# A change to a kernel

A Trainium2 kernel in raw Bass. Each change is traced through the code before it is run; then its result is given, and at the end why.

## The inputs

From the reference program:

~~~python
kernel_name = 'mk_macaron_d1_jaxref_r8_0da64a'
_drawn_inputs = setup_inputs
def setup_inputs(seed: int=0):
    np.random.seed(seed)
    _w = jnp.asarray
    def _L0_attn_setup():
        import jax, jax.numpy as jnp
        import numpy as np
        BATCH, SEQ, D_EMBED, N_HEADS, D_HEAD = (1, 256, 128, 16, 64)
        MASK_VAL = 10000000000.0
        key = jax.random.key(seed)
        ks = jax.random.split(key, 5)
        s = 1.0 / np.sqrt(D_EMBED).astype(np.float32)
        return {'x': jax.random.normal(ks[0], (BATCH, SEQ, D_EMBED), jnp.float32), 'W_Q': jax.random.normal(ks[1], (N_HEADS, D_HEAD, D_EMBED), jnp.float32) * s, 'W_K': jax.random.normal(ks[2], (N_HEADS, D_HEAD, D_EMBED), jnp.float32) * s, 'W_V': jax.random.normal(ks[3], (N_HEADS, D_HEAD, D_EMBED), jnp.float32) * s, 'W_O': jax.random.normal(ks[4], (N_HEADS, D_EMBED, D_HEAD), jnp.float32) * s}
    _L0_attn_in = _L0_attn_setup()
    def _L0_ffn_setup():
        import jax, jax.numpy as jnp
        import numpy as np
        NEG_INF = jnp.float32(-1000000000.0)
        def _router(x, Wr, br, top_k=2):
            logits = jnp.einsum('bsd,de->bse', x, Wr) + br
            _, top_idx = jax.lax.top_k(logits, top_k)
            num_experts = logits.shape[-1]
            mask = jnp.any(top_idx[..., None] == jnp.arange(num_experts), axis=-2)
            sparse_logits = jnp.where(mask, logits, NEG_INF)
            weights = jax.nn.softmax(sparse_logits, axis=-1)
            return (weights, top_idx, mask)
        key = jax.random.key(seed)
        ks = jax.random.split(key, 8)
        B, S, D, E, H = (4, 256, 128, 8, 512)
        sd = 1.0 / np.sqrt(D)
        sh = 1.0 / np.sqrt(H)
        x = jax.random.normal(ks[0], (B, S, D), dtype=jnp.float32)
        Wr = jax.random.normal(ks[1], (D, E), dtype=jnp.float32) * sd
        br = jnp.zeros((E,), dtype=jnp.float32)
        W1 = jax.random.normal(ks[2], (E, D, H), dtype=jnp.float32) * sd
        b1 = jnp.zeros((E, H), dtype=jnp.float32)
        W2 = jax.random.normal(ks[3], (E, H, D), dtype=jnp.float32) * sh
        b2 = jnp.zeros((E, D), dtype=jnp.float32)
        return {'x': x, 'Wr': Wr, 'br': br, 'W1': W1, 'b1': b1, 'W2': W2, 'b2': b2}
    _L0_ffn_in = _L0_ffn_setup()
    _d = {'L0_attn_x': _L0_attn_in['x'], 'L0_attn_W_Q': _L0_attn_in['W_Q'], 'L0_attn_W_K': _L0_attn_in['W_K'], 'L0_attn_W_V': _L0_attn_in['W_V'], 'L0_attn_W_O': _L0_attn_in['W_O'], 'L0_ffn_Wr': _L0_ffn_in['Wr'], 'L0_ffn_br': _L0_ffn_in['br'], 'L0_ffn_W1': _L0_ffn_in['W1'], 'L0_ffn_b1': _L0_ffn_in['b1'], 'L0_ffn_W2': _L0_ffn_in['W2'], 'L0_ffn_b2': _L0_ffn_in['b2']}
    _x0 = _d['L0_attn_x']
    _d['L0_attn_x'] = jax.random.normal(jax.random.fold_in(jax.random.key(seed), 1), (8, 512, 128), dtype=_x0.dtype)
    del _x0
    return _d
def setup_inputs(seed=0):
    import zlib
    import numpy as np
    out = dict(_drawn_inputs(seed))
    spreads = {'L0_ffn_br': (0.0, 0.1), 'L0_ffn_b1': (0.0, 0.1), 'L0_ffn_b2': (0.0, 0.1)}
    factors = {}
    for name, (base, spread) in spreads.items():
        noise = np.random.default_rng([zlib.crc32(name.encode()), seed]).standard_normal(out[name].shape)
        drawn = base * np.exp(spread * noise) if base else spread * noise
        out[name] = jnp.asarray(drawn.astype(out[name].dtype))
    for name, factor in factors.items():
        out[name] = (out[name] * factor).astype(out[name].dtype)
    return out
~~~

## The kernel

This version passes the check below. Parts that the changes do not touch are left out, as marked.

~~~python
import concourse.bass as bass
from concourse import mybir
from contextlib import ExitStack
def macaron_block_kernel(
    nc: bass.Bass,
    x: bass.AP,
    w_q: bass.AP,
    w_k: bass.AP,
    w_v: bass.AP,
    w_o: bass.AP,
    w_r: bass.AP,
    b_r: bass.AP,
# ... lines 13 to 17 left out
):
# ... lines 19 to 24 left out
    AX = mybir.AxisListType
    P = 128
    BATCH, SEQ, D = x.shape
    HEADS, DH, _ = w_q.shape
    TOKENS = BATCH * SEQ
    TILES = TOKENS // P
    QT = SEQ // P
    PAIRS = HEADS // 2
    STEPS = BATCH * PAIRS
    EXPERTS, _, HIDDEN = w_1.shape
    CHUNKS = HIDDEN // P
    TOP = 2
# ... lines 37 to 39 left out
    R = 2
    TS = R * P
    ROW = D + 16
    TOK, BEST, GATE1, STEP = range(D, D + 4)
# ... lines 44 to 46 left out
    UNITS = [(0, range(0, 1)), (0, range(1, 3)), (0, range(3, 5)), (0, range(5, BATCH)), *((1, range(b, b + 1)) for b in range(BATCH))]
    U1 = 4
    TABLES = [[(0, full_tiles(3), range(0, 3)), (full_tiles(3), full_tiles(5), range(3, 5)), (full_tiles(5), NT, range(5, BATCH))],
              [(0, full_tiles(6), range(0, 6)), (full_tiles(6), full_tiles(7), range(6, 7)), (full_tiles(7), NT, range(7, BATCH))]]
    TURNS = [(TABLES[0][2][0],), ()]
# ... lines 52 to 63 left out
    with ctx:
        def sb(name, shape, dt=fp32):
            return ctx.enter_context(nc.sbuf_tensor(name, shape, dt))
        def sem(name):
            return ctx.enter_context(nc.semaphore(name))
        ident = sb("ident", [P, P])
# ... lines 70 to 72 left out
        ones = sb("ones", [P, P])
# ... lines 74 to 79 left out
        wr_sb = sb("wr_sb", [D, EXPERTS])
        br_bc = sb("br_bc", [P, EXPERTS])
# ... lines 82 to 93 left out
        xs = sb("xs", [P, TILES, D])
        lot = Lots("arena", 11776)
        xr0 = lot(TILES * ROW).rearrange("p (t d) -> p t d", t=TILES)
# ... lines 97 to 100 left out
        P_COL = [0, P, 3 * P, 6 * P]
# ... lines 102 to 129 left out
        half_var = sb("half_var", [P, TILES])
        rstd = sb("rstd", [P, TILES])
        shift = sb("shift", [P, TILES])
# ... lines 133 to 152 stand in the diff
        place_f = sb("place_f", [P, 2])
        own = sb("own", [P, EXPERTS])
        own_row = sb("own_row", [P, EXPERTS])
# ... lines 156 to 190 left out
        x_slots = [nc.dram_tensor(f"x_slots{f}", [SPARE + TS, ROW], fp32).ap() for f in range(2)]
# ... lines 192 to 195 left out
        psum = ctx.enter_context(nc.psum_tensor("psum", [P, 8, 512], fp32))
        bank = [psum[:, i, :] for i in range(8)]
        x_loaded = [sem(f"x_loaded{u}") for u in range(U1)]
# ... lines 199 to 205 stand in the diff
        chain = sem("chain")
        norm_ready = sem("norm_ready")
        xr_ready = sem("xr_ready")
        xrt_ps = sem("xrt_ps")
        xt_taken = sem("xt_taken")
        logits_ps = sem("logits_ps")
        logits_taken = sem("logits_taken")
        delta_ready = sem("delta_ready")
        exp_delta = sem("exp_delta")
        counts_ready = sem("counts_ready")
        places_ps = sem("places_ps")
        places_taken = sem("places_taken")
        routed = sem("routed")
# ... lines 219 to 222 left out
        order_ps = sem("order_ps")
        hits_ready = sem("hits_ready")
        facts_ps = sem("facts_ps")
        tabled = sem("tabled")
# ... lines 227 to 235 left out
        up_ps = sem("up_ps")
# ... lines 237 to 271 left out
        def wait(engine, semaphore, value):
            if value > 0:
                engine.wait_ge(semaphore, value)
        S_USES, PT_USES, PT_ACT, PT_DVE, V_PAIRS = 3, 5, 3, 2, 4
        def number_of(engine, table, n, most_it_can_be):
            _, values = nc.values_load_multi_w_load_instructions(
# ... lines 278 to 286 left out
        def tables(f, t):
            return f * len(TABLES[0]) + t + 1
        def stored(n):
            return 16 * (n // YRING + 1)
        def last_in_place(j, tiles):
            return [n for n in range(tiles) if n % YRING == j][-1]
        def batch_rows(rows, b):
            return rows[b * SEQ:(b + 1) * SEQ, :].rearrange("(t p) d -> p t d", p=P)
# ... lines 295 to 300 stand in the diff
        SCATTERED = 16 * TOP * QT
        def pair_cols(i):
            return slice(i % PAIRS * P, (i % PAIRS + 1) * P)
        LONG, SHORT, SIDES = bank[0:2], bank[2:4], bank[4:6]
        RING_A, RING_B, RING_C, O_BANK = bank[4:8]
# ... lines 306 to 311 stand in the diff
            both = (SIDES, SIDES, SHORT, LONG)[t]
            col = 2 * P if t == 0 else 0
            return both[h][:, col:col + (t + 1) * P]
# ... lines 315 to 333 left out
        def _(sp):
            def blank_rows(f, row):
                rows = x_slots[f][bass.ds(row, TS), :].rearrange("(p r) d -> p (r d)", r=R)
# ... lines 337 to 349 left out
            def blank_ends(f, first, experts):
                _, values = nc.values_load_multi_w_load_instructions(
# ... lines 352 to 420 left out
                    fetch_results(n - FETCH_AT)
            for b in range(NT - FETCH_AT, BATCH):
                fetch_results(b)
# ... lines 424 to 435 stand in the diff
            for rows in (xr0, *xr1):
                pool.memset(rows[:, :, STEP + 1:ROW], 0.0)
# ... lines 438 to 447 stand in the diff
            for f in range(2):
# ... lines 449 to 457 stand in the diff
            pool.iota(behind[:, :, :], pattern=[[TS, NT], [1, R]], base=TOKENS, channel_multiplier=R,
                      allow_small_or_imprecise_dtypes=True).then_inc(const_ready, 1)
            pool.wait_ge(const_ready, 2)
            pool.tensor_scalar(behind[:, :, :], behind[:, :, :], 1.0 / TOKENS, None, ALU.mult)
            pool.tensor_scalar(slot_no[:, :], slot_no[:, :], 0.5, None, ALU.add)
            pool.affine_select(out=causal[:, SEQ - P:SEQ], in_=causal[:, SEQ - P:SEQ], compare_op=ALU.is_ge, fill=MASKED, base=0,
                               pattern=[[-1, P]], channel_multiplier=1).then_inc(const_ready, 1)
            def put(u, k, t, done):
                f = UNITS[u][0]
                at_tile = unit_tiles(u).start + t
                pool.indirect_dma_start(
                    out=x_slots[f][:, :], out_offset=bass.IndirectOffsetOnAxis(ap=slot[f][:, k, at_tile:at_tile + 1], axis=0),
                    in_=rows_of(u)[:, t, :], in_offset=None).then_inc(done, 16)
            def join(b):
                pool.wait_ge(ya_loaded[b % 2], SCATTERED * (b // 2 + 1))
                batch = xs[:, b * QT:(b + 1) * QT, :]
                pool.tensor_tensor(batch, batch, xa[b % 2], ALU.add).then_inc(first_added, 1)
                pool.wait_ge(first_added, b)
                pool.tensor_tensor(batch, batch, xc[b % 2], ALU.add).then_inc(joined, 1)
            def all_stored(tiles):
                for j in range(YRING):
                    pool.wait_ge(y_stored[j], stored(last_in_place(j, tiles)))
# ... lines 480 to 484 left out
            def put_results(n):
                pool.wait_ge(y_ready, NT + n + 1)
                for r in range(R):
# ... lines 488 to 528 stand in the diff
                all_stored(tiles)
                pool.wait_ge(found, b + 1)
                for t in range(QT):
                    if b == 0:
                        pool.wait_ge(up_ps, 2 * tiles + 3 + t * 3 // 2)
                    for k in range(TOP):
                        fetch(b, t, k, tiles)
            for i in range(STEPS):
# ... lines 537 to 540 left out
                if s < QT and b + 2 < BATCH:
                    if s == 0:
                        pool.wait_ge(xat_ps, b + 1)
                        wait(pool, joined, b + 1)
# ... lines 545 to 571 left out
        def _(act):
# ... lines 573 to 575 left out
            def normalise(g):
                for t in range(g * QT, (g + 1) * QT):
                    ins = act.activation(xr0[:, t, 0:D], xs[:, t, :], ACT.Identity, bias=shift[:, t:t + 1], scale=rstd[:, t:t + 1])
                ins.then_inc(xr_ready, 1)
            def take_rows(g, source):
                act.wait_ge(xrt_ps, g + 1)
                wait(act, logits_ps, g - 1)
                act.activation(xt[g % 2][:, :], source, ACT.Copy).then_inc(xt_taken, 1)
            def take_gates(u):
                act.wait_ge(delta_ready, u + 1)
                width = unit_tiles(u).stop - unit_tiles(u).start
                act.activation(e_delta[:, 0:width], delta[:, 0:width], ACT.Exp).then_inc(exp_delta, 1)
            def take_weights(n):
                act.wait_ge(wt_ps, n + 1)
                cols = slice(n % 2 * 512, (n % 2 + 1) * 512)
                dst = (wq_hi, wk_hi, wv_hi, wo_t)[n // 2]
                act.activation(dst[:, cols], WT_BANKS[n % 3], ACT.Copy, scale=SCALE if n < 2 else 1.0).then_inc(wt_hi_ready, 1)
# ... lines 593 to 692 left out
                high_x(1, 1)
                high_w(1, 2)
            def normalise_unit(u):
# ... lines 696 to 716 stand in the diff
            attention()
            experts(1)
            for b in range(BATCH):
                act.wait_ge(combined, b + 1)
                act.dma_start(batch_rows(out_rows, b), xs[:, b * QT:(b + 1) * QT, :]).then_inc(out_stored, 16)
        @block.vector
        def _(dve):
            chained = [0]
            def mark(ins):
                chained[0] += 1
                ins.then_inc(chain, 1)
                return chained[0]
            def after(step):
                dve.wait_ge(chain, step)
            def link(ins):
                after(mark(ins))
            def go_on(work, steps=1):
                for n, _ in enumerate(work):
                    if n + 1 == steps:
                        return
            def finish(work):
                for _ in work:
                    pass
# ... lines 740 to 788 left out
            def normalise(tokens, dst, col, ready):
                for n in range(tokens.shape[1]):
                    ins = dve.tensor_scalar(dst[:, n, 0:D], tokens[:, n, :], mean[:, col + n:col + n + 1],
                                            rstd[:, col + n:col + n + 1], ALU.subtract, ALU.mult)
                    if n % QT == QT - 1:
                        ins.then_inc(ready, 1)
                    yield
            def width(u):
                return unit_tiles(u).stop - unit_tiles(u).start
            def wide(per_token, u):
                return per_token.rearrange("p (t o) -> p t o", o=1).broadcast_to([P, width(u), EXPERTS])
            def per_expert(row, u):
# ... lines 801 to 841 stand in the diff
                rows = rows_of(u)
                ahead = next_row[f][:, :]
                dve.wait_ge(places_ps, u + 1)
# ... lines 845 to 847 left out
                dve.tensor_tensor(ahead, ahead, source[:, w * EXPERTS:(w + 1) * EXPERTS], ALU.add).then_inc(places_taken, 1)
                yield
                dve.wait_ge(places_taken, u + 1)
# ... lines 851 to 860 left out
                    after(step)
                both = [P, TOP, w, EXPERTS]
                step = mark(dve.tensor_tensor(at[:, :, 0:w, :], hot[:, :, 0:w, :],
# ... lines 864 to 886 stand in the diff
                step = mark(dve.tensor_tensor(own_row[:, :], own[:, :], ahead[:, :], ALU.mult))
                yield
                after(step)
                step = mark(dve.tensor_reduce(own_end[:, :], own_row[:, :], AX.X, ALU.add))
# ... lines 891 to 898 left out
                else:
# ... lines 900 to 903 left out
                    dve.tensor_scalar(key_diag[:, :], ident[:, :], key[:, 0:1], None, ALU.mult).then_inc(key_ready, 1)
# ... lines 905 to 919 left out
            def order_tiles(f, t, source):
                n0, n1, _ = TABLES[f][t]
# ... lines 922 to 939 left out
            def write_table(f, t, source):
                n0, n1, _ = TABLES[f][t]
# ... lines 942 to 986 left out
            def split_weights(n):
                cols = slice(n % 2 * 512, (n % 2 + 1) * 512)
                hi, lo = ((wq_hi, wq_lo), (wk_hi, wk_lo), (wv_hi, wv_lo))[n // 2]
                dve.wait_ge(wt_hi_ready, n + 1)
                dve.scalar_tensor_tensor(out=lo[:, cols], in0=WT_BANKS[n % 3], scalar=SCALE if n < 2 else 1.0,
                                         in1=hi[:, cols].bitcast(fp32), op0=ALU.mult, op1=ALU.subtract,
                                         ).then_inc(wt_lo_ready, 1)
# ... lines 994 to 1004 left out
            def take_row(f, n, work=()):
# ... lines 1006 to 1024 left out
                ins = dve.tensor_tensor(gate[n % 4][:, :], share[:, :], row[:, :, GATE1], ALU.add)
# ... lines 1026 to 1041 left out
            def take_y(f, n, work=()):
                c = f * NT + n
                dve.wait_ge(y_ps, c + 1)
                dve.wait_ge(chain, b2_done[f, n])
                for r in range(R):
                    if r > 0:
                        go_on(work)
                    ins = dve.scalar_tensor_tensor(out=y_sb[n % YRING][:, r, :], in0=Y_BANKS[n % 2][:, r * D:(r + 1) * D],
                                                   scalar=gate[n % 4][:, r:r + 1], in1=b2g[f][n % 4][:, r, :],
                                                   op0=ALU.mult, op1=ALU.add)
                ins.then_inc(y_ready, 1)
            def split_for_attention(b):
                dve.wait_ge(xn_hi_ready, b + 1)
                dve.tensor_tensor(xn_lo[b % 2][:, :], RING_A, xn_hi[b % 2][:, :].bitcast(fp32),
                                  ALU.subtract).then_inc(xn_lo_ready, 1)
            def experts(f):
# ... lines 1058 to 1064 left out
                for n in range(f, NT):
                    turning = n + 1 in TURNS[f]
                    pace = 3 if f == 0 and n >= NT - 5 else 1
                    combining = f == 1 and n >= COMBINE_AT
# ... lines 1069 to 1087 stand in the diff
                        finish(work)
                    if f == 0 and n == NT - 4:
                        work = first_norm()
                    if f == 1 and n == 2:
# ... lines 1092 to 1111 left out
                    if f == 1 and n == 14:
                        finish(write_table(1, 2, AUX[:, 2 * P:]))
                    if f == 1 and n == COMBINE_AT:
                        work = chain_of(combine(0), combine(1))
                    if turning:
# ... lines 1117 to 1139 stand in the diff
                        go_on(work, pace)
                    go_on(among)
                    if n + 2 < NT and n + 2 not in TURNS[f]:
# ... lines 1143 to 1149 left out
            def split_q(i):
                dve.wait_ge(q_hi_ready, i + 1)
                dve.tensor_tensor(q_lo[i % 2][:, :], Q_BANK, q_hi[i % 2][:, :].bitcast(fp32), ALU.subtract).then_inc(qk_lo_ready, 1)
            def split_k(i):
                dve.wait_ge(k_hi_ready, i + 1)
                dve.tensor_tensor(k_lo[i % 2][:, :], K_BANK, k_hi[i % 2][:, :].bitcast(fp32), ALU.subtract).then_inc(qk_lo_ready, 1)
# ... lines 1156 to 1189 left out
            def combine(b):
                for k in range(TOP):
                    dve.wait_ge(ye_loaded[b], 16 * TOP)
                    ins = dve.tensor_tensor(batch_of(b), batch_of(b), ye[b][k], ALU.add)
# ... lines 1194 to 1293 left out
            def unit_moments(u):
                cols = unit_tiles(u)
                yield from moments(cols)
                dve.scalar_tensor_tensor(out=shift[:, cols], in0=mean[:, cols], scalar=-1.0, in1=rstd[:, cols],
                                         op0=ALU.mult, op1=ALU.mult).then_inc(norm_ready, 1)
                yield
            def unit_measures(u):
                dve.wait_ge(x_loaded[u], 16)
                yield from measure(xs[:, unit_tiles(u), :], unit_tiles(u).start)
            def name_tiles():
                dve.tensor_scalar(its_expert[:, 0:1], number[:, :], EXPERTS - 1, None, ALU.bitwise_and)
                link(dve.tensor_scalar(its_expert[:, 1:2], number[:, :], 3, None, ALU.logical_shift_right))
                dve.tensor_copy(number_f[:, :], number[:, :])
                link(dve.tensor_copy(place_f[:, :], its_expert[:, :]))
                dve.tensor_scalar(own[:, :], own_row[:, :], place_f[:, 0:1], None, ALU.is_equal)
                dve.tensor_scalar(facts[:, 1:2], place_f[:, 0:1], -1.0, float(EXPERTS), ALU.mult, ALU.add)
                dve.tensor_scalar(begins[:, :], place_f[:, 0:1], float(REGION), None, ALU.mult)
# ... lines 1311 to 1342 stand in the diff
            experts(1)
            for b in range(2, BATCH):
                finish(combine(b))
# ... lines 1346 to 1361 stand in the diff
                wide = w * EXPERTS
                pe.matmul(dst[:, 0:wide], before_bf[:, :], count_bf[:, 0:wide], start=True, stop=False)
                for t in range(1, w):
                    pe.matmul(dst[:, t * EXPERTS:wide], ones_bf[:, :], count_bf[:, 0:wide - t * EXPERTS],
# ... lines 1366 to 1369 left out
                ins.then_inc(places_ps, 1)
            def spread_keys(t, dst):
                pe.wait_ge(key_ready, t + 1)
                pe.matmul(dst[:, 0:P], ones[:, :], key_diag[:, :], start=True, stop=True).then_inc(keys_ps, 1)
            def order_tiles(f, t, dst):
                pe.wait_ge(there_ready, tables(f, t))
                ahead, of = (later_bf[:, :], ones_bf[:, 0:1]) if f else (before_bf[:, :], there_bf[:, :])
                pe.matmul(dst[:, 0:1], ahead, of, start=True, stop=True).then_inc(order_ps, 1)
            def list_tiles(f, t, dst):
                pe.wait_ge(hits_ready, tables(f, t))
                pe.matmul(dst[:, 8:8 + 3 * NT], ones[:, :], hits[:, :, :].rearrange("p i n -> p (i n)"), start=True, stop=True).then_inc(facts_ps, 1)
            def prepare_bias():
                rows = EXPERTS * CHUNKS
                pe.transpose(bank[5][:, 0:rows], b1_nat, ident[0:rows, 0:rows]).then_inc(bias_ps, 1)
            def prepare_weights(n):
                pe.wait_ge(w_loaded, 64)
                wait(pe, wt_hi_ready, n - 2)
                wait(pe, wt_lo_ready, min(n - 2, 6))
                for a in range(4):
                    j = 4 * (n % 2) + a
                    rows = (wq_nat, wk_nat, wv_nat)[n // 2][:, j, :] if n < 6 else wo_nat[:, 2 * j:2 * j + 2, :].rearrange("e a h -> e (a h)")
                    ins = pe.transpose(WT_BANKS[n % 3][:, a * P:(a + 1) * P], rows, ident[:, :])
                ins.then_inc(wt_ps, 1)
# ... lines 1393 to 1426 left out
            def know(f, n):
                if starts_table(f, n):
                    pe.wait_ge(tabled, tables(f, table_of(f, n)))
# ... lines 1430 to 1435 left out
            def experts(f):
                if f == 0:
                    transpose_x(f, 0)
                    know(f, 0)
                for n in range(f, NT):
# ... lines 1441 to 1467 stand in the diff
                        list_tiles(1, 1, AUX[:, 2 * P:])
                    if f == 1 and n == 4:
                        pe.wait_ge(tabled, tables(1, 1))
# ... lines 1471 to 1473 left out
                    if f == 1 and n == 8:
                        pe.wait_ge(logits_taken, U1 + 8)
# ... lines 1476 to 1493 left out
            def project_v(c, ring):
# ... lines 1495 to 1498 left out
                rows = slice(c % QT * P, (c % QT + 1) * P)
# ... lines 1500 to 1566 left out
            def attention():
# ... lines 1568 to 1619 left out
                transposes(STEPS - 1)
                project_out(STEPS - 2)
                spread_keys(1, AUX)
# ... lines 1623 to 1654 stand in the diff
            pe.wait_ge(w2_loaded, 32)
            experts(0)
            attention()
# ... lines 1658 to 1678 left out
~~~

## The check

Each version is built for the chip and then run in the instruction-level simulator with its race detector on. The run must end, and the outputs must be finite and agree with the reference within bounds. A version can fail by a data race, a semaphore race, a deadlock, NaN or inf, wrong values, a read of memory that it has not written, or a refusal by the build. The simulator fills memory that was never written with NaN and refuses most reads of bytes that still belong to an earlier tile.

## Change 1, to the kernel above

~~~diff
--- before.py
+++ after.py
@@ -133,20 +133,22 @@
         ln_t = sb("ln_t", [P, TILES])
         xt = [sb(f"xt{i}", [D, SEQ]) for i in range(2)]
         tok = sb("tok", [P, TILES], i32)
-        rank = sb("rank", [P, EXPERTS])
         WIDE = max(len(batches) for _, batches in UNITS) * QT
-        logit, cand, eq, place = (sb(n, [P, WIDE, EXPERTS]) for n in ("logit", "cand", "eq", "place"))
+        logit, raw, top, place = (sb(n, [P, WIDE, EXPERTS]) for n in ("logit", "raw", "top", "place"))
+        top_no = sb("top_no", [P, WIDE, EXPERTS], mybir.dt.uint32)
+        assert EXPERTS == 8
+        expert_no = sb("expert_no", [P, EXPERTS])
+        wr_centred = sb("wr_centred", [D, EXPERTS])
         hot = sb("hot", [P, TOP, WIDE, EXPERTS])
         at = sb("at", [P, TOP, WIDE, EXPERTS])
         count_bf = sb("count_bf", [P, WIDE * EXPERTS], bf16)
-        most, key2, delta, e_delta, gate0 = (sb(n, [P, WIDE]) for n in ("most", "key2", "delta", "e_delta", "gate0"))
-        at_row = sb("at_row", [P, TOP, WIDE])
+        delta, e_delta, gate0 = (sb(n, [P, WIDE]) for n in ("delta", "e_delta", "gate0"))
         slot = [sb(f"slot{f}", [P, TOP, TILES], i32) for f in range(2)]
         REGION = TOKENS + TS
         SPARE = EXPERTS * REGION
         assert TOKENS // TS * EXPERTS == P
         next_row = [sb(f"next_row{f}", [P, EXPERTS]) for f in range(2)]
-        reached = sb("reached", [P, EXPERTS])
+        reached = [sb(f"reached{t}", [P, EXPERTS]) for t in range(2)]
         tile_no = sb("tile_no", [P, NT])
         number = sb("number", [P, 1], i32)
         its_expert = sb("its_expert", [P, 2], i32)
@@ -199,7 +201,10 @@
         router_w_loaded = sem("router_w_loaded")
         w_loaded = sem("w_loaded")
         w2_loaded = sem("w2_loaded")
+        ident_zero, ident_ready = sem("ident_zero"), sem("ident_ready")
         const_ready = sem("const_ready")
+        numbered = sem("numbered")
+        centre_ps, centred = sem("centre_ps"), sem("centred")
         zeros_ready = sem("zeros_ready")
         wt_ps, wt_hi_ready, wt_lo_ready = sem("wt_ps"), sem("wt_hi_ready"), sem("wt_lo_ready")
         bias_ps, bias_ready = sem("bias_ps"), sem("bias_ready")
@@ -295,6 +300,8 @@
         def unit_tiles(u):
             batches = UNITS[u][1]
             return slice(batches[0] * QT, (batches[-1] + 1) * QT)
+        def first_unit(g):
+            return [g in batches for _, batches in UNITS[:U1]].index(True)
         def rows_of(u):
             f, batches = UNITS[u]
             return xr1[batches[0] % 2] if f else xr0[:, unit_tiles(u), :]
@@ -306,6 +313,7 @@
         Q_BANK, K_BANK = bank[2:4]
         XT_BANK, AUX = bank[2], bank[3]
         WT_BANKS = [bank[0], bank[1], bank[2]]
+        LOGIT_BANKS = [bank[5], bank[0], bank[1], bank[5]]
         H_BANKS = [(bank[0], bank[1]), (bank[4], bank[5])]
         Y_BANKS = [bank[6], bank[7]]
         def score_tile(t, h):
@@ -424,12 +432,18 @@
             sp.wait_ge(out_stored, 16 * BATCH)
         @block.gpsimd
         def _(pool):
+            pool.memset(ident[:, :], 0.0).then_inc(ident_zero, 1)
+            pool.memset(ones[:, :], 1.0)
+            pool.wait_ge(ident_zero, 1)
+            pool.affine_select(out=ident[:, :], in_=ident[:, :], compare_op=ALU.not_equal, fill=1.0, base=0,
+                               pattern=[[-1, P]], channel_multiplier=1).then_inc(ident_ready, 1)
+            pool.iota(number[:, :], pattern=[[0, 1]], base=0, channel_multiplier=1)
+            pool.iota(own_row[:, :], pattern=[[1, EXPERTS]], base=0, channel_multiplier=0,
+                      allow_small_or_imprecise_dtypes=True).then_inc(numbered, 1)
             pool.memset(blank[:, :], 0.0)
-            pool.memset(ident[:, :], 0.0)
             pool.memset(causal[:, :], 0.0)
             pool.memset(before_bf[:, :], 1.0)
             pool.memset(ones_bf[:, :], 1.0)
-            pool.memset(ones[:, :], 1.0)
             for f in range(2):
                 pool.memset(todo[f][:, :], 1.0)
             pool.memset(batches_ahead[:, :], 0.0)
@@ -438,10 +452,8 @@
             pool.memset(hits[:, :, :], 0.0).then_inc(const_ready, 1)
             pool.wait_ge(const_ready, 1)
             pool.memset(blank[:, :].rearrange("p (r d) -> p r d", r=R)[:, :, BEST], -1.0).then_inc(zeros_ready, 1)
-            pool.affine_select(out=ident[:, :], in_=ident[:, :], compare_op=ALU.not_equal, fill=1.0, base=0,
-                               pattern=[[-1, P]], channel_multiplier=1)
             pool.iota(tok[:, :], pattern=[[P, TILES]], base=0, channel_multiplier=1)
-            pool.iota(rank[:, :], pattern=[[-1, EXPERTS]], base=EXPERTS, channel_multiplier=0,
+            pool.iota(expert_no[:, :], pattern=[[1, EXPERTS]], base=0, channel_multiplier=0,
                       allow_small_or_imprecise_dtypes=True)
             pool.affine_select(out=before_bf[:, :], in_=before_bf[:, :], compare_op=ALU.is_gt, fill=0.0, base=0,
                                pattern=[[1, P]], channel_multiplier=-1)
@@ -449,9 +461,6 @@
                 pool.iota(next_row[f][:, :], pattern=[[REGION, EXPERTS]], base=0, channel_multiplier=0,
                           allow_small_or_imprecise_dtypes=True)
             pool.iota(slot_no[:, :], pattern=[[1, R]], base=0, channel_multiplier=R,
-                      allow_small_or_imprecise_dtypes=True)
-            pool.iota(number[:, :], pattern=[[0, 1]], base=0, channel_multiplier=1)
-            pool.iota(own_row[:, :], pattern=[[1, EXPERTS]], base=0, channel_multiplier=0,
                       allow_small_or_imprecise_dtypes=True)
             pool.iota(tile_no[:, :], pattern=[[1, NT]], base=0, channel_multiplier=0,
                       allow_small_or_imprecise_dtypes=True)
@@ -488,41 +497,13 @@
                     pool.indirect_dma_start(
                         out=y_rows[:, :], out_offset=bass.IndirectOffsetOnAxis(ap=y_tok[n % YRING][:, r:r + 1], axis=0),
                         in_=y_sb[n % YRING][:, r, :], in_offset=None).then_inc(y_put[n % YRING], 16)
-            def keep_beside(number_put):
-                if number_put == 10:
-                    pool.wait_ge(logits_ps, 4)
-                if number_put == 12:
-                    pool.wait_ge(logits_ps, 5)
-                if number_put == 14:
-                    pool.wait_ge(wt_ps, 3)
-                if number_put == 16:
-                    pool.wait_ge(order_ps, 1)
-                if number_put == 18:
-                    pool.wait_ge(xrt_ps, 6)
-                if number_put == 20:
-                    pool.wait_ge(xrt_ps, 7)
-                if number_put == 22:
-                    pool.wait_ge(places_ps, 3)
-                if number_put == 24:
-                    pool.wait_ge(logits_ps, 6)
-                if number_put == 26:
-                    pool.wait_ge(logits_ps, 7)
-                if number_put == 28:
-                    pool.wait_ge(wt_ps, 4)
-                if number_put == 30:
-                    pool.wait_ge(wt_ps, 5)
-                if number_put == 32:
-                    pool.wait_ge(wt_ps, 8)
-                if number_put in range(34, 48, 2):
-                    pool.wait_ge(up_ps, number_put // 2 - (16 if number_put < 40 else 15))
-                if number_put >= 48 and number_put % 2 == 0:
-                    pool.wait_ge(up_ps, 9 + (number_put - 48) * 5 // 7)
             for u in range(U1):
                 pool.wait_ge(routed, u + 1)
                 for t in range(unit_tiles(u).stop - unit_tiles(u).start):
+                    if t % QT == 0:
+                        pool.wait_ge(xr_ready, UNITS[u][1][t // QT] + 1)
                     for k in range(TOP):
                         number_put = TOP * (unit_tiles(u).start + t) + k
-                        keep_beside(number_put)
                         wait(pool, x_lane[number_put % UNDERWAY], 16 * (number_put // UNDERWAY))
                         put(u, k, t, x_lane[number_put % UNDERWAY])
             for b, tiles in ((0, FIRST_DONE), (1, NT)):
@@ -696,21 +677,32 @@
                 act.wait_ge(norm_ready, u + 1)
                 for g in UNITS[u][1]:
                     normalise(g)
+            def turned_rows(g):
+                take_rows(g, bank[6 + g % 2])
+            turned_rows(0)
             normalise_unit(0)
-            for u in range(U1):
-                for g in UNITS[u][1]:
-                    take_rows(g, bank[6 + g % 2])
-                if u == U1 - 2:
-                    for n in range(3):
-                        take_weights(n)
-                if u + 1 < U1:
-                    normalise_unit(u + 1)
-                    take_gates(u)
+            take_gates(0)
+            for g in range(1, 5):
+                turned_rows(g)
+            act.wait_ge(norm_ready, 2)
+            normalise(1)
+            take_gates(1)
+            turned_rows(5)
+            normalise(2)
+            turned_rows(6)
+            act.wait_ge(norm_ready, 3)
+            normalise(3)
+            take_gates(2)
+            turned_rows(7)
+            normalise(4)
+            for n in range(3):
+                take_weights(n)
+            normalise_unit(3)
+            take_gates(3)
             for n in range(3, 8):
                 take_weights(n)
             prepare_bias()
             high_w(0, 0)
-            take_gates(U1 - 1)
             high_x(0, 0)
             high_w(0, 1)
             experts(0)
@@ -801,41 +793,60 @@
                 return row.rearrange("p (o e) -> p o e", o=1).broadcast_to([P, width(u), EXPERTS])
             def take_logits(u, source):
                 w = width(u)
+                tiles = unit_tiles(u)
                 dve.wait_ge(logits_ps, (UNITS[u][1][-1] + 1) + BATCH * UNITS[u][0])
-                dve.tensor_tensor(logit[:, 0:w, :], source[:, 0:w * EXPERTS].rearrange("p (t e) -> p t e", e=EXPERTS),
-                                  per_expert(br_bc[:, :], u), ALU.add).then_inc(logits_taken, 1)
+                if UNITS[u][0] == 0:
+                    step = mark(dve.tensor_tensor(raw[:, 0:w, :], source[:, tiles.start * EXPERTS:tiles.stop * EXPERTS].rearrange("p (t e) -> p t e", e=EXPERTS),
+                                                  wide(rstd[:, tiles], u), ALU.mult))
+                    after(step)
+                    dve.tensor_tensor(logit[:, 0:w, :], raw[:, 0:w, :], per_expert(br_bc[:, :], u), ALU.add).then_inc(logits_taken, 1)
+                else:
+                    dve.tensor_tensor(logit[:, 0:w, :], source[:, 0:w * EXPERTS].rearrange("p (t e) -> p t e", e=EXPERTS),
+                                      per_expert(br_bc[:, :], u), ALU.add).then_inc(logits_taken, 1)
             def choose(u):
                 w = width(u)
                 rows = rows_of(u)
                 dve.wait_ge(logits_taken, u + 1)
-                def hottest(values, largest, best, hot_k):
-                    step = mark(dve.tensor_reduce(largest, values, AX.X, ALU.max))
+                for t in range(w):
+                    ins = dve.max(top[:, t, :], logit[:, t, :])
+                    if t + 1 == w:
+                        step = mark(ins)
                     yield
-                    after(step)
-                    step = mark(dve.tensor_tensor(eq[:, 0:w, :], values, wide(largest, u), ALU.is_equal))
+                after(step)
+                for t in range(w):
+                    ins = dve.max_index(top_no[:, t, :], top[:, t, :], logit[:, t, :])
+                    if t + 1 == w:
+                        step = mark(ins)
                     yield
-                    after(step)
-                    step = mark(dve.tensor_tensor(eq[:, 0:w, :], eq[:, 0:w, :], per_expert(rank[:, :], u), ALU.mult))
-                    yield
-                    after(step)
-                    step = mark(dve.tensor_reduce(best, eq[:, 0:w, :], AX.X, ALU.max))
-                    yield
-                    after(step)
-                    step = mark(dve.tensor_tensor(hot_k, per_expert(rank[:, :], u), wide(best, u), ALU.is_equal))
-                    yield
-                    after(step)
-                yield from hottest(logit[:, 0:w, :], most[:, 0:w], rows[:, :, BEST], hot[:, 0, 0:w, :])
-                step = mark(dve.scalar_tensor_tensor(out=cand[:, 0:w, :], in0=hot[:, 0, 0:w, :], scalar=-3e38, in1=logit[:, 0:w, :],
-                                                     op0=ALU.mult, op1=ALU.add))
-                yield
-                after(step)
-                yield from hottest(cand[:, 0:w, :], delta[:, 0:w], key2[:, 0:w], hot[:, 1, 0:w, :])
+                dve.tensor_tensor(delta[:, 0:w], top[:, 0:w, 1], top[:, 0:w, 0], ALU.subtract).then_inc(delta_ready, 1)
+                after(step)
+                both = [P, TOP, w, EXPERTS]
+                step = mark(dve.tensor_tensor(
+                    hot[:, :, 0:w, :], expert_no[:, :].rearrange("p (k t e) -> p k t e", k=1, t=1).broadcast_to(both),
+                    top_no[:, 0:w, 0:TOP].rearrange("p t (k o) -> p k t o", o=1).broadcast_to(both), ALU.is_equal))
+                yield
+                dve.tensor_scalar(rows[:, :, BEST], top_no[:, 0:w, 0], -1.0, float(EXPERTS), ALU.mult, ALU.add)
+                after(step)
                 dve.tensor_tensor(count_bf[:, 0:w * EXPERTS].rearrange("p (t e) -> p t e", e=EXPERTS), hot[:, 0, 0:w, :],
                                   hot[:, 1, 0:w, :], ALU.add).then_inc(counts_ready, 1)
-                dve.tensor_tensor(delta[:, 0:w], delta[:, 0:w], most[:, 0:w], ALU.subtract).then_inc(delta_ready, 1)
-                yield
                 dve.tensor_copy(rows[:, :, TOK].bitcast(i32), tok[:, unit_tiles(u)])
                 yield
+            def weigh(u):
+                w = width(u)
+                rows = rows_of(u)
+                dve.wait_ge(exp_delta, u + 1)
+                step = mark(dve.tensor_scalar(gate0[:, 0:w], e_delta[:, 0:w], 1.0, 2.0, ALU.add, ALU.mult))
+                yield
+                after(step)
+                step = mark(dve.reciprocal(gate0[:, 0:w], gate0[:, 0:w]))
+                yield
+                after(step)
+                step = mark(dve.tensor_tensor(rows[:, :, GATE1], gate0[:, 0:w], e_delta[:, 0:w], ALU.mult))
+                yield
+                after(step)
+                step = mark(dve.tensor_tensor(rows[:, :, STEP], gate0[:, 0:w], rows[:, :, GATE1], ALU.subtract))
+                yield
+                after(step)
             def place_rows(u, source):
                 f = UNITS[u][0]
                 w = width(u)
@@ -864,23 +875,10 @@
                                               place[:, 0:w, :].rearrange("p (o t) e -> p o t e", o=1).broadcast_to(both), ALU.mult))
                 yield
                 after(step)
-                step = mark(dve.tensor_reduce(at_row[:, :, 0:w], at[:, :, 0:w, :], AX.X, ALU.add))
-                yield
-                after(step)
-                dve.wait_ge(exp_delta, u + 1)
-                step = mark(dve.tensor_scalar(gate0[:, 0:w], e_delta[:, 0:w], 1.0, 2.0, ALU.add, ALU.mult))
-                yield
-                after(step)
-                step = mark(dve.reciprocal(gate0[:, 0:w], gate0[:, 0:w]))
-                yield
-                after(step)
-                step = mark(dve.tensor_tensor(rows[:, :, GATE1], gate0[:, 0:w], e_delta[:, 0:w], ALU.mult))
-                yield
-                after(step)
-                step = mark(dve.tensor_tensor(rows[:, :, STEP], gate0[:, 0:w], rows[:, :, GATE1], ALU.subtract))
-                yield
-                after(step)
-                dve.tensor_copy(slot[f][:, :, unit_tiles(u)], at_row[:, :, 0:w]).then_inc(routed, 1)
+                if f == 1:
+                    yield from weigh(u)
+                with nc.allow_low_precision(reason="whole numbers under 2 to the 24th, all but one of each sum zero"):
+                    dve.tensor_reduce(slot[f][:, :, unit_tiles(u)], at[:, :, 0:w, :], AX.X, ALU.add).then_inc(routed, 1)
                 yield
             def seek_tiles(f, t, ahead):
                 last = t == len(TABLES[f]) - 1
@@ -1069,19 +1067,12 @@
                     among = work if f == 1 and not combining else ()
                     if not combining:
                         go_on(work, pace)
-                    if f == 0 and n == 2:
-                        finish(order)
-                        finish(write_table(0, 1, AUX))
-                    elif n >= 2 and n not in TURNS[f]:
+                    if n >= 2 and n not in TURNS[f]:
                         take_y(f, n - 2, among)
                     if turning:
                         take_y(f, n - 1)
                     if not combining:
                         go_on(work, pace)
-                    if f == 0 and n == 4:
-                        finish(order_tiles(0, 2, AUX))
-                    if f == 0 and n == 5:
-                        finish(write_table(0, 2, AUX))
                     if f == 0 and n == 6:
                         work = find_all()
                     if f == 0 and n == NT - 5:
@@ -1117,23 +1108,11 @@
                         low_w(f, n + 1)
                     if n + 1 < NT:
                         low_x(f, n + 1)
-                        if f == 0 and n == 1:
-                            order = order_tiles(0, 1, AUX)
-                            go_on(order, 2)
-                        if f == 0 and n == 2:
-                            take_y(0, 0)
                         among = work if f == 1 and not combining else ()
                         go_on(among)
                         if f == 0 and n == 0:
-                            work = place_rows(U1 - 1, bank[4])
-                            go_on(work)
                             take_row(f, 0)
                         take_row(f, n + 1, among)
-                    if f == 0 and n == 0:
-                        finish(work)
-                        finish(seek_tiles(0, 1, reached[:, :]))
-                    if f == 0 and n == 2:
-                        finish(seek_tiles(0, 2, next_row[0]))
                     if combining:
                         go_on(work)
                     elif pace > 1:
@@ -1311,32 +1290,47 @@
                 link(dve.tensor_scalar(place_f[:, 1:2], place_f[:, 1:2], float(TS), None, ALU.mult))
                 link(dve.tensor_tensor(begins[:, :], begins[:, :], place_f[:, 1:2], ALU.add))
                 link(dve.tensor_scalar(facts[:, 0:1], begins[:, :], -float(SPARE), None, ALU.add))
-            for u in range(2):
-                finish(unit_measures(u))
-                finish(unit_moments(u))
+            def side_by_side(*works):
+                works = list(works)
+                while works:
+                    works = [work for work in works if next(work, works) is not works]
+            def table(t, ahead):
+                yield from seek_tiles(0, t, ahead)
+                yield from order_tiles(0, t, AUX)
+                yield from write_table(0, t, AUX)
+            dve.wait_ge(numbered, 1)
+            name_tiles()
             dve.wait_ge(router_w_loaded, 48)
+            dve.wait_ge(centre_ps, 1)
+            dve.scalar_tensor_tensor(out=wr_centred[:, :], in0=AUX[:, 2 * P:2 * P + EXPERTS], scalar=-1.0 / D, in1=wr_sb[:, :],
+                                     op0=ALU.mult, op1=ALU.add).then_inc(centred, 1)
+            finish(unit_measures(0))
+            finish(unit_moments(0))
             dve.wait_ge(const_ready, 2)
-            for u in range(U1):
-                take_logits(u, bank[5])
-                finish(choose(u))
-                if u + 2 < U1:
-                    finish(unit_measures(u + 2))
-                if u + 1 < U1:
-                    finish(place_rows(u, bank[4]))
-                if u + 2 < U1:
-                    finish(unit_moments(u + 2))
-                if u == 1:
-                    name_tiles()
-                    dve.wait_ge(const_ready, 3)
-                    finish(seek_tiles(0, 0, next_row[0]))
-                    finish(order_tiles(0, 0, bank[3]))
-                    finish(write_table(0, 0, bank[3]))
-                if u == 2:
-                    link(dve.tensor_copy(reached[:, :], next_row[0][:, :]))
-                    for n in range(3):
-                        split_weights(n)
+            def place_unit(u):
+                yield from choose(u)
+                yield from weigh(u)
+                yield from place_rows(u, bank[4])
+            take_logits(0, LOGIT_BANKS[0])
+            finish(place_unit(0))
+            finish(unit_measures(1))
+            side_by_side(unit_moments(1), unit_measures(2))
+            take_logits(1, LOGIT_BANKS[1])
+            side_by_side(place_unit(1), unit_moments(2))
+            link(dve.tensor_copy(reached[0][:, :], next_row[0][:, :]))
+            take_logits(2, LOGIT_BANKS[2])
+            side_by_side(place_unit(2), unit_measures(3))
+            link(dve.tensor_copy(reached[1][:, :], next_row[0][:, :]))
+            side_by_side(table(0, reached[0]), unit_moments(3))
+            take_logits(3, LOGIT_BANKS[3])
+            finish(place_unit(3))
+            dve.wait_ge(const_ready, 3)
+            for n in range(3):
+                split_weights(n)
             for n in range(3, 6):
                 split_weights(n)
+            finish(table(1, reached[1]))
+            finish(table(2, next_row[0]))
             dve.wait_ge(w2_loaded, 32)
             experts(0)
             attention()
@@ -1346,16 +1340,23 @@
         @block.tensor
         def _(pe):
             def transpose_rows(g, rows, dst):
-                pe.wait_ge(xr_ready, g + 1)
+                if g >= BATCH:
+                    pe.wait_ge(xr_ready, g + 1)
                 for t in range(QT):
                     ins = pe.transpose(dst[:, t * P:(t + 1) * P], rows[:, t, 0:D], ident[:, :])
                 ins.then_inc(xrt_ps, 1)
-            def logits(g, dst, col):
+            def logits(g, dst, col, weights=wr_sb):
                 pe.wait_ge(xt_taken, g + 1)
                 for t in range(QT):
                     to = col + t * EXPERTS
-                    ins = pe.matmul(dst[:, to:to + EXPERTS], xt[g % 2][:, t * P:(t + 1) * P], wr_sb[:, :], start=True, stop=True)
+                    ins = pe.matmul(dst[:, to:to + EXPERTS], xt[g % 2][:, t * P:(t + 1) * P], weights[:, :], start=True, stop=True)
                 ins.then_inc(logits_ps, 1)
+            def turn_tokens(g):
+                pe.wait_ge(x_loaded[first_unit(g)], 16)
+                wait(pe, xt_taken, g - 1)
+                transpose_rows(g, xs[:, g * QT:(g + 1) * QT, :], bank[6 + g % 2])
+            def first_logits(g):
+                logits(g, LOGIT_BANKS[first_unit(g)], g * QT * EXPERTS, wr_centred)
             def count(u, dst):
                 pe.wait_ge(counts_ready, u + 1)
                 w = unit_tiles(u).stop - unit_tiles(u).start
@@ -1441,27 +1442,17 @@
                     turning = n + 1 in TURNS[f]
                     if not turning and n + 1 < NT:
                         transpose_x(f, n + 1)
-                    if f == 0 and n == 1:
-                        pe.wait_ge(places_taken, U1)
                     up(f, n)
                     if f == 1 and n == 1:
                         project_out(STEPS - 1)
                     if f == 1 and n == 2:
                         pe.wait_ge(o_added, BATCH)
-                    if f == 0 and n == 2:
-                        list_tiles(0, 1, AUX)
                     if n >= 1:
                         down(f, n - 1)
                     if turning:
                         transpose_x(f, n + 1)
                     if n + 1 < NT:
                         know(f, n + 1)
-                    if f == 0 and n == 3:
-                        pe.wait_ge(tabled, tables(0, 1))
-                    if f == 0 and n in (1, 3):
-                        order_tiles(0, 1 + n // 2, AUX)
-                    if f == 0 and n == 4:
-                        list_tiles(0, 2, AUX)
                     if f == 1 and n == 1:
                         order_tiles(1, 1, AUX[:, P:])
                     if f == 1 and n == 2:
@@ -1623,32 +1614,50 @@
                 know(1, 1)
                 transpose_x(1, 1)
                 attend(STEPS - 1)
+            def place_unit(u):
+                wait(pe, places_taken, u)
+                count(u, bank[4])
+            def table(t):
+                order_tiles(0, t, AUX)
+                list_tiles(0, t, AUX)
+                pe.wait_ge(tabled, tables(0, t))
+            pe.wait_ge(ident_ready, 1)
+            pe.wait_ge(router_w_loaded, 48)
+            pe.matmul(AUX[:, 2 * P:2 * P + EXPERTS], ones[:, :], wr_sb[:, :], start=True, stop=True).then_inc(centre_ps, 1)
+            turn_tokens(0)
+            pe.wait_ge(centred, 1)
+            first_logits(0)
+            turn_tokens(1)
+            turn_tokens(2)
             pe.wait_ge(const_ready, 2)
-            pe.wait_ge(router_w_loaded, 48)
-            for u in range(U1):
-                batches = UNITS[u][1]
-                for n, g in enumerate(batches):
-                    wait(pe, xt_taken, g - 1)
-                    transpose_rows(g, xr0[:, g * QT:(g + 1) * QT, :], bank[6 + g % 2])
-                    if n == 0 and u > 0:
-                        pe.wait_ge(logits_taken, u)
-                    if n == (1 if u == U1 - 1 else 0) and u > 0:
-                        wait(pe, places_taken, u - 1)
-                        count(u - 1, bank[4])
-                    if n > 0:
-                        logits(g - 1, bank[5], (n - 1) * QT * EXPERTS)
-                logits(batches[-1], bank[5], (len(batches) - 1) * QT * EXPERTS)
-                if u == 2:
-                    for n in range(3):
-                        prepare_weights(n)
-                    order_tiles(0, 0, bank[3])
-                    list_tiles(0, 0, bank[3])
+            place_unit(0)
+            first_logits(1)
+            turn_tokens(3)
+            first_logits(2)
+            turn_tokens(4)
+            first_logits(3)
+            turn_tokens(5)
+            place_unit(1)
+            first_logits(4)
+            turn_tokens(6)
+            first_logits(5)
+            turn_tokens(7)
+            place_unit(2)
+            first_logits(6)
+            order_tiles(0, 0, AUX)
+            first_logits(7)
+            list_tiles(0, 0, AUX)
+            for n in range(3):
+                prepare_weights(n)
+            place_unit(3)
             for n in range(3, 8):
                 prepare_weights(n)
             pe.wait_ge(logits_taken, U1)
             prepare_bias()
-            pe.wait_ge(places_taken, U1 - 1)
-            count(U1 - 1, bank[4])
+            pe.wait_ge(tabled, tables(0, 0))
+            table(1)
+            table(2)
+            pe.wait_ge(places_taken, U1)
             pe.wait_ge(wt_hi_ready, 8)
             pe.wait_ge(wt_lo_ready, 6)
             pe.wait_ge(bias_ready, 1)
~~~

### Trace

1. Hunks, in order.
- Buffers: `rank`, `cand`, `eq`, `most`, `key2`, `at_row` go. `raw`, `top`, `top_no` (uint32), `expert_no`, `wr_centred` come. `reached` becomes a list of two.
- Semaphores: `ident_zero`, `ident_ready`, `numbered`, `centre_ps`, `centred`.
- `first_unit`, and `LOGIT_BANKS` = banks 5, 0, 1, 5.
- Pool start: `ident`, `ones`, `number`, `own_row` are made first.
- Pool puts: `keep_beside` goes; a wait on `xr_ready` comes.
- ACT prologue: raw tokens are taken before normalising, in a new order.
- DVE: `take_logits` scales by `rstd`; `choose` uses max and max_index; `weigh` is split out; `slot` is written by the reduce.
- DVE `experts(0)`: the late placing and tables 1 and 2 leave.
- DVE prologue: `side_by_side`, all three tables, `const_ready` 3 waited later.
- PE: transposes read `xs`; the matching experts and prologue changes follow.

2. Algebra. `wr_centred` = wr + (-1/D)·(column sum of wr), the sum coming from `ones` times `wr_sb`. Then x·wr_centred = (x − mean)·wr, and `raw` multiplies by `rstd`, the same as multiplying normalised rows. Unit 3 starts at tile 20, so `take_logits` reads columns 160 to 255 of bank 5; `first_logits(5)` writes from 5·4·8 = 160. These agree.

3. Constants. Does PE read `ones` before it is written? `memset(ones)` precedes the `affine_select` that raises `ident_ready`, and PE waits for that. A Pool instruction completes when all eight cores do, and each core takes its share in order, so `ones` is covered. `ident_zero` orders the memset before the select. `name_tiles()` now waits only for `numbered`; it reads `number` and `own_row`, both issued no later than that increment. Pool has no memset of `facts`, `begins` or `own` that could cross it. `expert_no`, `tok` and `next_row` precede `const_ready` 2, which DVE awaits before unit 0.

4. `const_ready` 3 covers the 0.5 added to `slot_no` and the scaling of `behind` (and `causal`). Previously it was awaited before `seek_tiles(0, 0, ...)`; now `side_by_side(table(0, reached[0]), ...)` runs before it. Does `table` read `slot_no` or `behind`? The bodies of `seek_tiles`, `order_tiles` and `write_table` are largely left out. Their printed parts name `own`, `own_row`, `ahead`, `key_diag`; the printed PE side names `hits` and `there_bf`. If `write_table` read either name, a race would follow. No printed line shows such a read, so this stays open as a risk.

5. `choose`. EXPERTS is 8, so each max input has eight values. The last max is marked and awaited before max_index reads `top`. `delta` reads only `top`. max_index is awaited before `hot` and BEST. BEST = 8 − index, equal to the old `rank` value. The comparison shape is [P, 2, w, 8], three free dimensions. `hot` is awaited before `count_bf`. The new mixed uint32/fp32 comparison converts to fp32, and the indices are small.

6. `slot`: the reduce adds at most one nonzero whole number below SPARE = 8·(4096 + 256) = 34816, below 2^24. The int32 output sits inside `allow_low_precision`, which contains no yield. `routed` is raised after `weigh`, so GATE1 and STEP are complete. Pool also awaits `xr_ready` for each batch, so columns 0:D are complete; DVE's fields are other columns.

7. First rounds on the queues. PE turns batch 0 (`x_loaded[0]`); ACT copies it; logits 0 needs `xt_taken` 1 and `centred`. DVE unit 0: `logits_ps` 1, `delta_ready` 1; ACT normalises 0 on `norm_ready` 1 and gives `exp_delta` 1. PE turns 1 and 2 (`xt_taken` 1), then counts on `counts_ready` 1. ACT copy 3 needs `logits_ps` 2, after that count, which needs nothing from ACT past copy 0. It moves.

8. Middle round. `place_unit(1)` on PE needs `counts_ready` 2; DVE needs `logits_ps` 3, and logits 1 and 2 stand earlier on PE. ACT then needs `norm_ready` 2 and `delta_ready` 2, both before DVE's wait for `exp_delta` 2. Unit 2: DVE needs `logits_ps` 5; ACT reaches `take_gates(2)` after copies 5 and 6 (needing `logits_ps` 5) and `norm_ready` 3, which the round with unit 1 raises. PE counts unit 2 after turn 7, needing `xt_taken` 6. It moves.

9. Last round. Table 0 needs `order_ps` and `facts_ps`; PE issues them around logits 7, which needs `xt_taken` 8 from a copy ACT makes after `take_gates(2)`. PE then prepares weights 0 to 2, so ACT passes three `take_weights`, normalises unit 3 on `norm_ready` 4 and gives `exp_delta` 4. PE count 3 follows those weights. Weights 3 to 7 need DVE splits, issued after unit 3. PE tables 1 and 2 come after `prepare_bias`; DVE's come after the splits. No cycle.

10. PSUM reuse. Unit 1 logits in bank 0 and unit 2 in bank 1 precede weight transposes there: PE has awaited `counts_ready` 2 and 3, raised after those reads. Bank 5's second use follows `counts_ready` 1; the bias follows `logits_taken` 4. Bank 4 is guarded by `places_taken` u, then U1 before experts. AUX's centre read precedes `centred`; table 1 there follows `tabled` 1. Banks 6 and 7 keep `xt_taken` g − 1. The Trainium skill warns that engines colliding on one bank and quadrant raise an error; these waits keep them apart.

11. Reused scratch. `delta` for u+1 follows `exp_delta` u+1; `e_delta` follows `weigh` because `delta_ready` comes later. `reached[0]` is copied after unit 1 (batches 0–2) and `reached[1]` after unit 2 (0–4), matching the ranges in TABLES[0]. Does interleaving measures of one unit with moments of another share scratch? Printed results are sliced by column; the bodies of `measure` and `moments` are left out. `side_by_side` uses its list as sentinel and drops finished generators correctly.

12. Removed waits. `keep_beside` only paced puts; lane waits remain. In `experts(0)`, n = 2 now takes y 0 on the general path; PE issues `down(0, 0)` at n = 1, so it arrives. `xs` is changed by Pool `join` only after y data, which follow every prologue transpose on PE. In the second pass `choose` with w = 4 yields 10 times instead of 13, and `place_rows` one fewer, so DVE may meet `places_ps` sooner among attention steps. That pacing code is left out; whether PE's count would then wait on DVE cannot be read.

13. Weighing. Every printed chain closes. The riskiest new access is table 0 running before `const_ready` 3, for which only the absence of a printed read speaks; next is the changed yield count. The riskiest access that does close is PE's weight write to banks 0 and 1, closed by `pe.wait_ge(counts_ready, u + 1)`. The forecast is a pass, with a race on `slot_no` or `behind` as the leading alternative.

Verdict before the run: it passes the check (chance of passing: 70 in 100).

### Result

The version passed the check. It also gave the right result on a Trainium2 chip.

## Why change 1 passed

A near version failed with a data race:

~~~text
PsumBankConflict: PSUM bank conflict (core 0): DVE READ(psum) and the earlier PE WRITE(psum) both use PSUM bank 5, partitions 0-31, and nothing orders them: the earlier instruction is PE instruction #45 and engine DVE is only synchronized with PE instructions through #37.
Prior Instruction I-14044 :  PE Matmult out=[dt.float32@psum_set+2680:[[4096, 128], [1, 8]]] in=[dt.float32@wr_centred_set:[[8, 128], [1, 8]], dt.float32@xt1_set+384:[[512, 128], [1, 128]]] start_tensor_calc=True stop_tensor_calc=True tile_size=(128, 128) tile_position=(0, 0)  update:S[logits_ps]++1
[cut]
~~~

From that version to this one:

~~~diff
--- before.py
+++ after.py
@@ -301,4 +301,6 @@
             batches = UNITS[u][1]
             return slice(batches[0] * QT, (batches[-1] + 1) * QT)
+        def first_unit(g):
+            return [g in batches for _, batches in UNITS[:U1]].index(True)
         def rows_of(u):
             f, batches = UNITS[u]
@@ -312,4 +314,5 @@
         XT_BANK, AUX = bank[2], bank[3]
         WT_BANKS = [bank[0], bank[1], bank[2]]
+        LOGIT_BANKS = [bank[5], bank[0], bank[1], bank[5]]
         H_BANKS = [(bank[0], bank[1]), (bank[4], bank[5])]
         Y_BANKS = [bank[6], bank[7]]
@@ -1309,17 +1312,18 @@
                 yield from weigh(u)
                 yield from place_rows(u, bank[4])
-            take_logits(0, bank[5])
+            take_logits(0, LOGIT_BANKS[0])
             finish(place_unit(0))
             finish(unit_measures(1))
             side_by_side(unit_moments(1), unit_measures(2))
-            take_logits(1, bank[5])
+            take_logits(1, LOGIT_BANKS[1])
             side_by_side(place_unit(1), unit_moments(2))
             link(dve.tensor_copy(reached[0][:, :], next_row[0][:, :]))
-            take_logits(2, bank[5])
+            take_logits(2, LOGIT_BANKS[2])
             side_by_side(place_unit(2), unit_measures(3))
             link(dve.tensor_copy(reached[1][:, :], next_row[0][:, :]))
             side_by_side(table(0, reached[0]), unit_moments(3))
-            take_logits(3, bank[5])
+            take_logits(3, LOGIT_BANKS[3])
             finish(place_unit(3))
+            dve.wait_ge(const_ready, 3)
             for n in range(3):
                 split_weights(n)
@@ -1349,9 +1353,9 @@
                 ins.then_inc(logits_ps, 1)
             def turn_tokens(g):
-                pe.wait_ge(x_loaded[[g in UNITS[u][1] for u in range(U1)].index(True)], 16)
+                pe.wait_ge(x_loaded[first_unit(g)], 16)
                 wait(pe, xt_taken, g - 1)
                 transpose_rows(g, xs[:, g * QT:(g + 1) * QT, :], bank[6 + g % 2])
             def first_logits(g):
-                logits(g, bank[5], g * QT * EXPERTS, wr_centred)
+                logits(g, LOGIT_BANKS[first_unit(g)], g * QT * EXPERTS, wr_centred)
             def count(u, dst):
                 pe.wait_ge(counts_ready, u + 1)
~~~

The easiest place to break was PE writing one unit's router logits while DVE still reads the previous unit's. `take_logits(1, ...)` waits only for `logits_ps` 3, and PE does not wait for that read before `first_logits(3)`; its `place_unit(1)` comes later.

The near version put every batch in `bank[5]`. In the message, `psum_set+2680` is 5·512 + 120, and 120 = 3·32 + 24: batch 3, last tile, matching `xt1_set+384`. Batch 3 belongs to unit 2. After the four matmuls of batch 2 come four transposes of batch 4 and four matmuls of batch 3, which fits #37 and #45. The DVE read is likely that of `take_logits(1, bank[5])`; the message prints no DVE instruction.

`LOGIT_BANKS = [bank[5], bank[0], bank[1], bank[5]]` puts units 1 and 2 in different banks. Bank 5 is written again only from `first_logits(5)`, after `place_unit(1)` has waited for `counts_ready` 2, and unit 0's read ended before `counts_ready` 1.

The deciding rule stands in the message and the Trainium skill's PSUM page: two engines conflict on one bank and quadrant even at disjoint columns, so separate logit columns did not protect the near version.

The trace in hindsight. The forecast was right. Step 10 comes nearest to deciding it: it follows reuse of banks 0, 1 and 5, but it never names the pair that failed in the near version, unit 2's logit write beside unit 1's read, and step 13 calls another access riskiest. The passing version lacks that fault because `LOGIT_BANKS` separates the two.

Steps 4, 11 and 12 left doubts on unprinted bodies: the early table before `const_ready` 3, shared scratch in `measure` and `moments`, and the changed yield count. The race detector reported none of these in this run, and the one chip run was right. Step 3's "Pool has no memset of `facts`, `begins` or `own`" holds on the printed lines: Pool's constant-making code before `def put` is printed in full and has none.

To carry over. When PE work is moved ahead of the DVE read that used to gate it, check for each PSUM bank and quadrant that the next PE write either is ordered with that read by waits or goes to another bank or quadrant; disjoint columns of one bank and quadrant are not enough.
